# A change to a kernel

A Trainium2 kernel in raw Bass. Each change is traced through the code before it is run; then its result is given, and at the end why.

## The kernel

This version passes the check below. Parts that the changes do not touch are left out, as marked.

~~~python
from contextlib import ExitStack
import concourse.bass as bass
from concourse import mybir
ALU = mybir.AluOpType
ACT = mybir.ActivationFunctionType
F32 = mybir.dt.float32
F16 = mybir.dt.float16
BF16 = mybir.dt.bfloat16
AX = mybir.AxisListType
P = 128
B = 4
T = 512
C = 64
S = T + C
D = 1024
KD = D // P
HD = 96
KV = 4
G = 4
H = KV * G
TT = T // P
ST = TT + 1
QC = 3
# ... lines 24 to 26 left out
AREA = 186368
# ... lines 28 to 30 left out
EV = 16
I = 2752
QI = I // B
GU = 11
GU_LAST = 2 * QI - (GU - 1) * P
DN = 2
# ... lines 37 to 40 left out
MAGIC = 1.5 * 2.0 ** 23
TILES = B * TT
NUNIT = GU + DN
def unit_shape(n):
    return (P if n < GU - 1 else GU_LAST, D) if n < GU else (P, I)
# ... lines 46 to 51 left out
CUT = 11 * P
HALF = QC * D // 2
# ... lines 54 to 61 stand in the diff
def out_units(kv):
    return [("WO", kv, t, h) for h in range(2) for t in range(TT)]
# ... lines 64 to 69 stand in the diff
    if b == B:
        side = labelled(b - 1, (SCALES + o[2][2:6], o[2][6:] + o[3])[j])
        if j == 0:
            return [], values, side
        gates = [("G", n) for n in range(FIRST_GATES)]
        return side[:1] + gates[:-1], values, side[1:2] + gates[-1:] + side[2:]
    if b == 0:
        before, first = {}, {0: LATE_KEYS, 1: q[1][:1], 2: q[1][1:2], 3: q[1][2:], 4: q[2][:1], 5: q[2][1:2],
# ... lines 78 to 84 stand in the diff
                12: o[1][6:] + q[0][:1], 13: q[0][1:2] + k[:2], 14: q[0][2:] + k[2:4], 15: k[4:] + o[2][:3]}
    else:
        then = {7: o[0][:4], 8: q[3][:1] + o[0][4:5], 9: o[0][5:] + q[3][1:2], 10: q[3][2:] + o[1][:1], 11: o[1][1:4],
                12: o[1][4:6], 13: o[1][6:], 14: o[2][:1], 15: o[2][1:2]}
    side = labelled(b - 1, before.get(j, [])) + labelled(b, first.get(j, []) + then.get(j, []))
# ... lines 90 to 126 left out
OUT_USES = [(b, kv, h) for b in range(B) for kv in range(KV) for h in range(2)]
# ... lines 128 to 146 left out
NG_UNITS = B * NUNIT
def halves_of(u):
    return 1 if u < GU else 2
def weight_units():
    g, units = 0, []
    for b in range(B):
        first, last = WEIGHTS_IN[b]
        for i in range(UNITS[b]):
            part = first + (last - first) * (i + 0.4) / UNITS[b]
# ... lines 156 to 158 left out
def split_items():
# ... lines 160 to 164 left out
    items += [(used(0, ("WO", kv, 0, h)) - 12, ("o", kv, h)) for kv in range(KV) for h in range(2)]
    return items
def staged_items():
    items = sorted(weight_units() + split_items())
    return [(0.0, i) for i in (("wv", 0), ("wv", 1), ("q", 0, 1), ("q", 0, 2))] + items
# ... lines 170 to 186 stand in the diff
PIECES = 4
TOKEN_AT = (-36.0, -26.0, -11.0, -2.0)
TOKEN_HI = (-26.5, -16.5, 9.0, 11.5)
TOKEN_TURN = (0.3, 4.5, 16.0, 20.0)
def stage_events():
    act, dve, sp = [], [], []
    done, split, lifted, kept = {0: 0.0, 1: 0.0, 2: 0.0, 3: 0.0}, 0.0, 0.0, [0.0, 0.0]
    for n, (t, i) in enumerate(STAGE):
# ... lines 195 to 206 left out
        g, halves = i[1], item_halves(i)
# ... lines 208 to 225 left out
def token_events(b):
    q = filled_at(b, ("Q", KV - 1, QC - 1))
    act, dve, pool, sp = [], [], [], []
    for t in range(TT):
        s, hi = q + TOKEN_AT[t], q + TOKEN_HI[t]
        sp += [(s - 8.0, "tokens", b, t), (q + TOKEN_TURN[t], "turn_tokens", b, t)]
# ... lines 232 to 240 stand in the diff
    pool = []
    for o in (o for step in ORDER for o in step):
        t = END[o]
        if o[0] == "S":
# ... lines 245 to 292 left out
    for n, use in enumerate(QUERY_USES):
        if direct(use):
            sp.append((filled_at(*QUERY_USES[n - 2]) + 0.3, "query_w", n))
    for n, (b, kv, h) in enumerate(OUT_USES):
# ... lines 297 to 300 left out
    b, kv, h = OUT_USES[n]
    return b, ("WO", kv, TT - 1, h)
ACT_ORDER, DVE_ORDER, POOL_ORDER, SP_ORDER = engine_events()
def splits_before(n, slot):
    return sum(1 for i, use in enumerate(QUERY_USES[:n]) if not direct(use) and i % 2 == slot)
def loads_before(use):
    n = QUERY[use]
# ... lines 308 to 313 stand in the diff
    return (None, KEYS[2 * c + 1]) if c < 2 else (0, LATE_KEYS[-1])
class Area:
    def __init__(self, nc, ctx, size):
        self.nc = nc
        ctx.enter_context(nc.sbuf_tensor("area", [P, size // 4], F32))
        self.base, self.size = nc.sbuf_base - size, size
        self.end, self.at = 0, {}
    def place(self, name, shape, dt, start):
        size = WIDTH[dt]
        for n in shape[1:]:
            size *= n
        self.at[name], self.end = start, -(-(start + size) // 32) * 32
        assert self.end <= self.size, name
        return self.nc.alloc_sbuf_tensor_at(name, shape, dt, offset=self.base + start)
    def take(self, name, shape, dt):
        return self.place(name, shape, dt, self.end)
class Kept:
    def __init__(self, nc, ctx):
        def sb(name, shape, dt):
            return ctx.enter_context(nc.sbuf_tensor(name, shape, dt))
        def sem(name):
            return ctx.enter_context(nc.semaphore(name))
        self.ident = sb("ident", [P, P], F32)
        self.minus_half = sb("minus_half", [P, TT], F32)
        self.s_w = sb("s_w", [P, B * NUNIT], F32)
        self.s_row = sb("s_row", [B * NUNIT, P], F32)
        self.w_first = sb("w_first", [P, 4 * QC * D], BF16)
        self.area = Area(nc, ctx, AREA)
# ... lines 342 to 346 left out
        self.ctx_lo = sem("ctx_lo")
        self.g_done = sem("g_done")
        self.w_out = sem("w_out")
# ... lines 350 to 353 left out
        self.s_row_up = sem("s_row_up")
def attention_tensors(area):
# ... lines 356 to 368 stand in the diff
        ("p_nat", [P, NN, 2 * S], F16),
        ("pT", [P, 2, PB, T], F16),
        ("x_acc", [P, TT, D], F32),
        ("wo2", [P, 2, 2, HALF], F16),
# ... lines 373 to 378 left out
def attention_phase(nc, ctx, x, ctxT, wqT, wkT, wvT, woT, w_gu, w_dn, x2, wq_c, wo_c, gu_q, dn_q, kept,
                    tensors, ffn):
    def sem(name):
        return ctx.enter_context(nc.semaphore(name))
    ident, minus_half, s_w, s_row = kept.ident, kept.minus_half, kept.s_w, kept.s_row
    w_first, w_first_in, x2_out = kept.w_first, kept.w_first_in, kept.x2_out
    (xc, xh, xnT, wq2, w_in, w_int, w_t, v_hi, v_lo, q2, k2, p_f, p_nat, pT, x_acc, wo2, o2, o3, stats, small) = tensors
    xnT_hi, xnT_lo = xnT[:, 0:KD, :], xnT[:, KD:2 * KD, :]
# ... lines 387 to 393 stand in the diff
    w_amax, w_inv = small[:, 40:42], small[:, 42:43]
    ps_g, ps_s = kept.ps_g, kept.ps_s
    ps_o = ctx.enter_context(nc.psum_tensor("ps_o", [P, 512], F32))
    x_lo_s, ctx_lo, g_done, pv_done, acc_done = kept.x_lo_s, kept.ctx_lo, kept.g_done, kept.pv_done, kept.acc_done
    w_out, w_turned, w_stored, s_row_up = kept.w_out, kept.w_turned, kept.w_stored, kept.s_row_up
    consts = sem("consts")
    dconsts = sem("dconsts")
    x_in = [sem(f"x_in{t}") for t in range(TT)]
    acc_in = sem("acc_in")
    ctx_in_s = sem("ctx_in_s")
    w_in_s = [sem(f"w_in_s{i}") for i in range(2)]
    e_in = [sem(f"e_in{i}") for i in range(2)]
    e_up = sem("e_up")
    e_out = sem("e_out")
    h_up = sem("h_up")
# ... lines 409 to 431 left out
    ctx_hi = sem("ctx_hi")
    v_up = sem("v_up")
    v_done = sem("v_done")
# ... lines 435 to 438 left out
    def bank(use):
        return ps_g[AT[use] % NG]
    def filled(eng, use):
        eng.wait_ge(g_done, AT[use] + 1)
    def evacuated(eng, use):
        kind = use[1][0]
        if kind == "WO":
            eng.wait_ge(acc_done, ADDED[use] + 1)
        elif kind == "ST":
            eng.wait_ge(s_row_up, 1)
        elif kind == "V":
            eng.wait_ge(v_done, VALUE[use] + 1)
        else:
            eng.wait_ge(ev_lo, SPLIT[use] + 1)
    def tile_no(b, t):
# ... lines 454 to 459 stand in the diff
        return xh[:, t % 2, :]
    def head(b, j):
# ... lines 462 to 467 left out
        kv, g = group_of(j)
# ... lines 469 to 471 left out
    def scores(t):
        return ps_s[t % 2][:, 0:S]
    def staged(eng, n):
        eng.wait_ge(w_in_s[n % 2], (n // 2 + 1) * EV)
# ... lines 476 to 482 stand in the diff
        kind, *a = STAGE[n][1]
        if kind == "wv":
            cols = slice(a[0] * HALF, (a[0] + 1) * HALF)
            return wv_hi[:, cols], wv_lo[:, cols]
        if kind == "q":
# ... lines 488 to 503 stand in the diff
    def queries_ready(eng, b, kv, g):
        src = None if b == 0 and kv == 0 else (b - 1 if kv == 0 else b)
        if g == G - 1:
            eng.wait_ge(q_moved, (head(b, 0) // G + kv + 1) * QC * EV)
        else:
            evacuated(eng, (src, ("Q", kv, g)))
    def sync(sp):
        def stage(n):
            if n >= 2:
# ... lines 513 to 519 stand in the diff
            elif kind == "wv":
                rows, cols, src = P, HALF, wvT[:, a[0] * HALF:(a[0] + 1) * HALF]
            elif kind == "q":
# ... lines 523 to 529 stand in the diff
            if kind == "q":
                slot = (a[0] * QC + a[1]) % 2
# ... lines 532 to 542 left out
        def out_w(n):
            _, kv, h = OUT_USES[n]
            filled(sp, out_done(n - 2))
            sp.wait_ge(wo_kept[h], KV * EV)
# ... lines 547 to 553 stand in the diff
            sp.dma_start(dst.rearrange("(p m) e -> p (m e)", m=4), w_t[:, at:at + width]).then_inc(w_stored[k % 2], EV)
        def tokens(b, t):
# ... lines 556 to 562 stand in the diff
            sp.wait_ge(x_lo_s, tile_no(b, t) + 1)
            if b is not None and t == 0:
# ... lines 565 to 574 stand in the diff
            sp.dma_start(x_acc[:], x[b * T:(b + 1) * T, :].rearrange("(t p) d -> p t d", p=P)).then_inc(acc_in, EV)
        def turn_p(b, j, t):
# ... lines 577 to 581 left out
        def move_q(b, kv):
            evacuated(sp, (b, ("Q", kv, QC - 1)))
            for c in range(QC):
                sp.dma_start(q2[32 * c:32 * c + 32, kv % 2, :, G - 1, :], q2[HD:P, kv % 2, :, c, :]).then_inc(
                    q_moved, EV)
        def move_k(b):
# ... lines 588 to 590 left out
            for c in range(QC):
                sp.dma_start(k2[32 * c:32 * c + 32, :, G - 1, :], k2[HD:P, :, c, :]).then_inc(k_moved, EV)
        def move_o(b, kv):
            sp.wait_ge(o_lo_s, head(b, kv * G + HEADS.index(G - 1)) + 1)
            for c in range(QC):
                sp.dma_start(o2[HD:P, kv % 2, :, c, :], o3[32 * c:32 * c + 32, :, :]).then_inc(o_moved, EV)
        def store_x(b, h):
            sp.wait_ge(acc_done, ADDED[b, ("WO", KV - 1, TT - 1, h)] + 1)
            c = slice(h * 512, (h + 1) * 512)
            sp.dma_start(x2[b * T:(b + 1) * T, c].rearrange("(t p) d -> p t d", p=P), x_acc[:, :, c]).then_inc(
# ... lines 601 to 607 stand in the diff
            sp.dma_start(w_first[:, first * D:end * D].rearrange("p (n e) -> p n e", e=D // 4),
                         gu_q[first:end].rearrange("u (i p) e -> p (u i) e", p=P)).then_inc(w_first_in, EV)
        run = {"stage": stage, "cache": cache, "query_w": query_w, "out_w": out_w, "keep": keep,
               "tokens": tokens, "turn_tokens": turn_tokens, "context": context, "residual": residual,
               "turn_p": turn_p, "move_q": move_q, "move_k": move_k,
               "move_o": move_o, "store_x": store_x, "first_gates": first_gates, **ffn["sync"](sp)}
# ... lines 614 to 619 stand in the diff
        tokens(None, 3)
        sp.dma_start(early_wq, wqT[0, :, 0:D]).then_inc(e_in[0], EV)
# ... lines 622 to 634 left out
    def gpsimd(pool):
# ... lines 636 to 644 left out
        def tokens_lo(b, t, h):
            lo, x, hi = [a[:, o + h * 512:o + (h + 1) * 512] for a, o in
                         ((halves(b, t), D), (token_tile(b, t), 0), (halves(b, t), 0))]
            if h == 0:
                pool.wait_ge(x_hi_s, tile_no(b, t) + 1)
# ... lines 650 to 659 stand in the diff
            pool.wait_ge(inv_done, tile(b, j, t) + 1)
            nc.gpsimd.tensor_scalar(f, f, inv_sum[:, j % 2, t:t + 1], P_UP, ALU.mult, ALU.mult).then_inc(p_scaled, 1)
        def chances_lo(b, j, t):
            f, h = p_f[:, tile(b, j, t) % NF, :], p_nat[:, t % NN, :]
            pool.wait_ge(p_high, tile(b, j, t) + 1)
            nc.gpsimd.tensor_tensor(h[:, S + C:2 * S], f[:, 0:T], h[:, 0:T], ALU.subtract)
            nc.gpsimd.tensor_tensor(h[:, S:S + C], f[:, T:S], h[:, T:S], ALU.subtract).then_inc(p_low, 1)
        run = {"power": power, "tokens_lo": tokens_lo, "context_lo": context_lo, "scaled": chances_scaled, "low": chances_lo,
               **ffn["gpsimd"](pool)}
# ... lines 669 to 674 stand in the diff
            run[what](*a)
    def tensor(pe):
# ... lines 677 to 679 left out
        def three(o, pairs, first, last):
            for i, (l_hi, l_lo, r_hi, r_lo) in enumerate(pairs):
                nc.tensor.matmul(o, l_hi, r_hi, start=(first and i == 0), stop=False)
                nc.tensor.matmul(o, l_hi, r_lo, start=False, stop=False)
                mm = nc.tensor.matmul(o, l_lo, r_hi, start=False, stop=(last and i == len(pairs) - 1))
            if last:
                mm.then_inc(g_done, 1)
        def chunks(part, n):
            return range(part * KD // n, (part + 1) * KD // n)
        def k_proj(use, part, n):
            b, (_, q, h, *_) = use
            if part == 0:
# ... lines 692 to 698 stand in the diff
            ws = [(c, slice(c * QC * P + q * P, c * QC * P + (q + 1) * P)) for c in chunks(part, n)]
            three(o, [(wk_hi[:, w], wk_lo[:, w], xnT_hi[:, c, s], xnT_lo[:, c, s]) for c, w in ws],
                  part == 0, part == n - 1)
        def v_proj(use, part, n):
            b, (_, s) = use
# ... lines 704 to 717 stand in the diff
        def q_proj(use, part, n):
            b, (_, kv, q) = use
            slot = (kv * QC + q) % 2
            if part == 0:
# ... lines 722 to 727 left out
                if kv == 0 and q == 0:
                    for t in range(TT):
                        pe.wait_ge(xn_turned[t], EV if b is None else b * EV + 2 * EV)
# ... lines 731 to 735 left out
        def out_proj(use, part, n):
            b, (_, kv, t, h) = use
            if t == 0 and h == 0:
                pe.wait_ge(o_lo_s, head(b, (kv + 1) * G))
                pe.wait_ge(o_moved, (b * KV + kv + 1) * QC * EV)
            if t == 0:
                if b:
                    pe.wait_ge(wo_in[h], ((b - 1) * KV + kv + 1) * EV)
# ... lines 744 to 750 left out
        def turn_scales(use, part, n):
            pe.wait_ge(w_small, smalls(B * NUNIT, 0))
            claim(use)
            nc.tensor.transpose(bank(use)[0:B * NUNIT, 0:P], s_w[:], ident[:]).then_inc(g_done, 1)
        def score_tile(b, j, t):
            kv, g = group_of(j)
            if t == 0:
                queries_ready(pe, b, kv, g)
                if kv == G - 1:
                    pe.wait_ge(k_moved, (b + 1) * QC * EV)
# ... lines 761 to 767 left out
            for i, (l, hl) in enumerate(((qh, 0), (qh, 1), (ql, 0))):
                nc.tensor.matmul(o[:, 0:T], l, k2[0:HD, hl, kv, 0:T], start=(i == 0), stop=(i == 2))
                mm = nc.tensor.matmul(o[:, T:S], l, k2[0:HD, hl, kv, T:S], start=(i == 0), stop=(i == 2))
            mm.then_inc(s_done, 1)
        def pv_tile(b, j, t):
            kv = j // G
            if t == 0:
                if j == 0:
                    evacuated(pe, values_use(b))
                if head(b, j):
                    pe.wait_ge(o_lo_s, head(b, j))
                for i in range(TT):
# ... lines 780 to 787 stand in the diff
                mm.then_inc(pv_done, 1)
        unit = {"K": k_proj, "V": v_proj, "Q": q_proj, "WO": out_proj, "ST": turn_scales}
        pe.wait_ge(consts, 3)
        pe.wait_ge(dconsts, 3)
# ... lines 792 to 795 left out
        for step in ORDER:
            for kind, b, *a in step:
# ... lines 798 to 805 left out
                else:
                    u, part = a
                    unit[u[0]]((b, u), part, parts(u))
    def scalar(act):
        DOWN = 1.0 / W_UP
        def w_split(n):
# ... lines 812 to 821 left out
            nc.scalar.activation(split_to(n)[0], split_from(n), ACT.Copy, scale=W_UP).then_inc(h_up, 1)
        def early_split(i):
            act.wait_ge(e_in[i], EV)
            hi, src = ((wq2[:, 0, 0, :], early_wq), (wk_hi, early_wk))[i]
            nc.scalar.activation(hi, src, ACT.Copy, scale=W_UP).then_inc(e_up, 1)
        def lift(g, h):
# ... lines 828 to 834 stand in the diff
            filled(act, use)
            if u[0] == "ST":
                nc.scalar.activation(s_row[:], bank(use)[0:B * NUNIT, 0:P], ACT.Copy).then_inc(s_row_up, 1)
            elif u[0] == "Q":
                nc.scalar.activation(q2[:, u[1] % 2, 0, u[2], :], bank(use)[:], ACT.Copy,
                                     scale=DOWN * SCALE).then_inc(ev_hi, 1)
            elif u[0] == "K":
                _, c, h, *_ = u
                nc.scalar.activation(k2[:, 0, c, h * (S // 2):(h + 1) * (S // 2)], bank(use)[:, 0:S // 2], ACT.Copy,
# ... lines 844 to 855 stand in the diff
            if n >= NF:
# ... lines 857 to 859 left out
        def chances_hi(b, j, t):
# ... lines 861 to 866 left out
            nc.scalar.activation(p_nat[:, t % NN, 0:S], p_f[:, tile(b, j, t) % NF, :], ACT.Copy).then_inc(p_high, 1)
        def out_hi(b, j):
# ... lines 869 to 872 left out
            if g == G - 1 and head(b, j) >= G:
                act.wait_ge(o_moved, (head(b, j) // G) * QC * EV)
            nc.scalar.activation(out_rows(j)[0], ps_o[0:HD, :], ACT.Copy, scale=1.0 / P_UP).then_inc(o_hi_s, 1)
        def tokens_hi(b, t):
            act.wait_ge(ln_y, tile_no(b, t) + 1)
# ... lines 878 to 893 stand in the diff
        tokens_hi(None, 2)
        tokens_hi(None, 3)
        evac(None, PRO[0])
# ... lines 897 to 907 left out
    def vector(dve):
        DOWN = 1.0 / W_UP
        def w_split(n):
            hi, lo = split_to(n)
            dve.wait_ge(h_up, split_no(n))
            nc.vector.scalar_tensor_tensor(lo, split_from(n), W_UP, hi, ALU.mult, ALU.subtract).then_inc(h_out, 1)
        def early_split(i):
            dve.wait_ge(e_up, i + 1)
            hi, lo, src = ((wq2[:, 0, 0, :], wq2[:, 0, 1, :], early_wq), (wk_hi, wk_lo, early_wk))[i]
            nc.vector.scalar_tensor_tensor(lo, src, W_UP, hi, ALU.mult, ALU.subtract).then_inc(e_out, 1)
        def norm_stats(b, t):
            first = tile_no(b, t) * 4
            dve.wait_ge(x_in[t], EV if b is None else b * EV + 2 * EV)
            for h in range(2):
                nc.vector.bn_stats(stats[:, h, :], token_tile(b, t)[:, h * 512:(h + 1) * 512]).then_inc(ln_st, 1)
            dve.wait_ge(ln_st, first + 2)
            dve.nop(nofuse=True)
            nc.vector.bn_aggr(mean_var[:, t, :], stats[:]).then_inc(ln_st, 1)
            dve.wait_ge(ln_st, first + 3)
            nc.vector.tensor_scalar(var_eps[:, t:t + 1], mean_var[:, t, 1:2], EPS, None, ALU.add).then_inc(ln_st, 1)
        def norm_tokens(b, t):
            dve.wait_ge(ln_pow, tile_no(b, t) + 1)
            nc.vector.tensor_scalar(token_tile(b, t), token_tile(b, t), mean_var[:, t, 0:1], rstd[:, t:t + 1],
                                    ALU.subtract, ALU.mult).then_inc(ln_y, 1)
        def evac(b, u):
# ... lines 933 to 943 stand in the diff
                _, kv, q = u
                nc.vector.scalar_tensor_tensor(q2[:, kv % 2, 1, q, :], bank(use)[:], DOWN * SCALE,
                                               q2[:, kv % 2, 0, q, :], ALU.mult, ALU.subtract).then_inc(ev_lo, 1)
            else:
                _, c, h, *_ = u
                s = slice(h * (S // 2), (h + 1) * (S // 2))
                nc.vector.scalar_tensor_tensor(k2[:, 1, c, s], bank(use)[:, 0:S // 2], DOWN, k2[:, 0, c, s],
                                               ALU.mult, ALU.subtract).then_inc(ev_lo, 1)
# ... lines 952 to 958 left out
        def out_lo(b, j):
            hi, lo = out_rows(j)
            dve.wait_ge(o_hi_s, head(b, j) + 1)
            nc.vector.scalar_tensor_tensor(lo, ps_o[0:HD, :], 1.0 / P_UP, hi, ALU.mult, ALU.subtract).then_inc(
                o_lo_s, 1)
# ... lines 964 to 976 stand in the diff
            dve.wait_ge(w_small, smalls(g, halves))
            if halves == 2:
                nc.vector.tensor_tensor(w_amax[0:rows, 0:1], w_amax[0:rows, 0:1], w_amax[0:rows, 1:2],
                                        ALU.max).then_inc(w_small, 1)
                dve.wait_ge(w_small, smalls(g, 3))
            nc.vector.tensor_scalar(s, w_amax[0:rows, 0:1], 1.0 / QMAX, S_MIN, ALU.mult, ALU.max).then_inc(w_small, 1)
            dve.wait_ge(w_small, smalls(g + 1, -1))
            nc.vector.reciprocal(w_inv[0:rows, :], s).then_inc(w_small, 1)
        def round_off(g, h):
            n = ITEM["w", g]
# ... lines 987 to 993 stand in the diff
            rows, _ = unit_part(g, h)
            at, width = turned_to(k)
            dve.wait_ge(w_out, k + 1)
# ... lines 997 to 999 left out
            nc.vector.transpose(w_t[0:rows, at:at + width].rearrange("p (m k c) -> p m k c", m=4, c=32),
                                w_int[0:rows, 0:width].rearrange("p (k c m) -> p m k c", c=32, m=4)).then_inc(w_turned, 1)
        def add_out(b, u):
            use = (b, u)
            _, kv, t, h = u
# ... lines 1005 to 1009 left out
            xs = x_acc[:, t, h * 512:(h + 1) * 512]
            nc.vector.scalar_tensor_tensor(xs, bank(use)[:], 1.0 / (W_UP * W_UP), xs, ALU.mult,
                                           ALU.add).then_inc(acc_done, 1)
# ... lines 1013 to 1019 stand in the diff
        run["begin"]()
# ... lines 1021 to 1043 left out
def ffn_phase(nc, ctx, x2, s_d, gu_q, dn_q, kept, out):
    NR = 4
# ... lines 1046 to 1051 left out
    def sem(name):
        return ctx.enter_context(nc.semaphore(name))
    place, at = kept.area.place, kept.area.at
    w_first, w_first_in, minus_half = kept.w_first, kept.w_first_in, kept.minus_half
    w_gu0 = w_first[:, 0:GU * D].rearrange("p (n e) -> p n e", n=4 * GU)
    x_ln = place("x_ln", [P, D], F32, at["xc"])
    x_int = place("x_int", [P, D], BF16, kept.area.end)
# ... lines 1059 to 1066 stand in the diff
    g_sb = place("g_sb", [P, 2, 512], F32, kept.area.end)
    u_sb = place("u_sb", [P, 2, 512], F32, kept.area.end)
    h_sb = place("h_sb", [P, I], F32, kept.area.end)
# ... lines 1070 to 1076 stand in the diff
    rstd = sb("rstd2", [P, 1], F32)
    x_max = sb("x_max", [P, 1], F32)
# ... lines 1079 to 1117 left out
    def sync_steps(sp):
        def ln_tile(t):
# ... lines 1120 to 1126 stand in the diff
            if isinstance(t, int) and t == 0:
                sp.wait_ge(kept.pv_done, B * H)
# ... lines 1129 to 1131 left out
        def x_transpose(t):
            sp.wait_ge(x_q, t + 2)
            first = isinstance(t, int) and t < 2
            if not first:
                sp.wait_ge(gu_done, t * NUSE)
            elif t == 1:
                sp.wait_ge(kept.pv_done, B * H)
            sp.nop(nofuse=True)
# ... lines 1140 to 1146 stand in the diff
            if q == 3:
                sp.wait_ge(kept.w_turned, turned)
                sp.wait_ge(kept.pv_done, B * H)
            for parity in range(2):
                sp.wait_ge(kept.w_stored[parity], stores_before(turned, parity) * EV)
            first, end = i * GU // PIECES, (i + 1) * GU // PIECES
            sp.dma_start(w_gu[:, ((q - 1) * GU + first) * 4:((q - 1) * GU + end) * 4, :],
                         gu_q[q * GU + first:q * GU + end].rearrange("u (i p) e -> p (u i) e", p=P)).then_inc(gu_in[q], EV)
# ... lines 1155 to 1157 left out
        def scales_in():
# ... lines 1159 to 1161 left out
            for q in range(B):
                sp.dma_start(s_gu[:, q * GU:(q + 1) * GU, :], rows[q, 0:GU, :].partition_broadcast(P)).then_inc(
                    s_gu_in[q], EV)
            for q in range(B):
                sp.dma_start(s_dn[:, q * DN * P:(q + 1) * DN * P].rearrange("p (u c) -> p u c", u=DN),
                             rows[q, GU:NUNIT, :].partition_broadcast(P)).then_inc(s_dn_in[q], EV)
        return {"ln_tile": ln_tile, "res_tile": res_tile, "x_transpose": x_transpose, "load_gates": load_gates,
                "scales_out": scales_out, "scales_in": scales_in}
    def sync(sp):
# ... lines 1171 to 1180 left out
        def load_down(q):
            c, n = q % 2, B * DN // 2
            first = q // 2 * n
            sp.dma_start(w_dn[:, c, first * 4:(first + n) * 4, :],
                         dn_q[c, first:first + n].rearrange("u (i p) e -> p (u i) e", p=P)).then_inc(dn_in[q], EV)
# ... lines 1186 to 1211 left out
    def gate_group(pe, t, n, x):
# ... lines 1213 to 1216 left out
        for k in range(KD):
            mm = nc.tensor.matmul(ps_gu[n % NR][:, 0:nb * 32], x[:, k, :], w[:, n0:n0 + nb, k * 32:(k + 1) * 32],
                                  start=(k == 0), stop=(k == KD - 1))
        mm.then_inc(gu_done, 1)
# ... lines 1221 to 1229 left out
    def tensor(pe):
        first_gate = tensor_steps(pe)
        def gates(t):
# ... lines 1233 to 1235 left out
        def down(t, first=False):
            pe.wait_ge(h_turned, t * EV + EV)
            for h in range(2):
                pe.wait_ge(d_read, t * 2 + (h + 1))
                for c in range(IC):
# ... lines 1241 to 1243 left out
                    mm = nc.tensor.matmul(ps_d[h][:], hT[0:rows, c, :],
                                          w_dn[0:rows, c // KC, 16 * h:16 * h + 16, c % KC * 32:(c % KC + 1) * 32],
                                          start=(c == 0), stop=(c == IC - 1))
                mm.then_inc(d_done, 1)
# ... lines 1248 to 1256 left out
    def scalar(act):
# ... lines 1258 to 1262 left out
        def gates(t):
# ... lines 1264 to 1269 left out
    def vector_steps(dve):
        def x_stats(t):
            s = t * NX
            dve.wait_ge(ln_in, t * EV + EV)
            for h in range(2):
                nc.vector.bn_stats(stats[:, h, :], x_ln[:, h * 512:(h + 1) * 512]).then_inc(x_small, 1)
            dve.wait_ge(x_small, s + 2)
            dve.nop(nofuse=True)
            nc.vector.bn_aggr(mean_var[:], stats[:]).then_inc(x_small, 1)
            dve.wait_ge(x_small, s + 3)
            nc.vector.tensor_scalar(var_eps[:], mean_var[:, 1:2], EPS, None, ALU.add).then_inc(x_small, 1)
        def x_norm(t):
# ... lines 1282 to 1286 left out
            nc.vector.tensor_reduce(x_max[:], x_ln[:], AX.X, ALU.max, apply_absolute_value=True).then_inc(x_small, 1)
# ... lines 1288 to 1291 left out
        def x_quant(t, turned=None):
# ... lines 1293 to 1307 left out
    def vector(dve):
# ... lines 1309 to 1338 left out
        def gates(t, nxt=None, turned=None, first=False):
# ... lines 1340 to 1354 left out
        def h_part(t, turned=None):
# ... lines 1356 to 1386 left out
        gates(0, first=True)
# ... lines 1388 to 1406 left out
def kernel_program(nc, x, ctxT, wqT, wkT, wvT, woT, w_gu, w_dn, out):
# ... lines 1408 to 1413 left out
    with ExitStack() as ctx:
        kept = Kept(nc, ctx)
# ... lines 1416 to 1419 left out
        with nc.Block() as block:
            @block.sync
            def _(sp):
# ... lines 1423 to 1425 left out
            def _(pool):
# ... lines 1427 to 1429 left out
            def _(pe):
# ... lines 1431 to 1433 left out
            def _(act):
# ... lines 1435 to 1437 left out
            def _(dve):
                attention[4](dve)
                ffn[4](dve)
def kernel(**inputs):
# ... lines 1442 to 1448 left out
    rows = [[kv * G * HD + (c * HD + i if i < HD else 3 * HD + 32 * c + i - HD) for c in range(QC) for i in range(P)]
            for kv in range(KV)]
# ... lines 1451 to 1459 left out
    gate, up, down = f("L0_ffn_w_gate"), f("L0_ffn_w_up"), f("L0_ffn_w_down")
    part = lambda w, q, a, e: w[q * QI + a:q * QI + e]
# ... lines 1462 to 1470 left out
~~~

## The check

Each version is built for the chip and then run in the instruction-level simulator with its race detector on. The run must end, and the outputs must be finite and agree with the reference within bounds. A version can fail by a data race, a semaphore race, a deadlock, NaN or inf, wrong values, a read of memory that it has not written, or a refusal by the build. The simulator fills memory that was never written with NaN and refuses most reads of bytes that still belong to an earlier tile.

## Change 1, to the kernel above

~~~diff
--- before.py
+++ after.py
@@ -54,8 +54,9 @@
 UNITS = (5, 17, 17, 13)
 WEIGHTS_IN = ((0.45, 1.0), (0.0, 1.0), (0.0, 1.0), (0.0, 0.75))
 KEYS = [("K", c, h) for c in range(QC) for h in range(2)]
-VALUES = [("V", ST - 1)] + [("V", s) for s in range(TT)]
-PRO = VALUES + [("Q", 0, 0), ("Q", 0, 1)] + KEYS[:2] + [("Q", 0, 2)] + KEYS[2:4]
+VALUES = [("V", s) for s in range(TT)]
+PAIR = ("V", TT)
+PRO = [PAIR] + VALUES + [("Q", 0, 0), ("Q", 0, 1)] + KEYS[:2] + [("Q", 0, 2)] + KEYS[2:4]
 SCALES = [("ST",)]
 FIRST_GATES = 4
 LATE_KEYS = [(*u, 0) for u in KEYS[4:]]
@@ -64,6 +65,7 @@
 def side_work(s):
     b, j = divmod(s, H)
     q = [[("Q", kv, c) for c in range(QC)] for kv in range(KV)]
+    pair = [PAIR] if b % 2 == 0 else []
     o = [out_units(kv) for kv in range(KV)]
     v, k = VALUES, KEYS
     values = [("PV", *divmod(s - 2, H), t) for t in range(ST)] if 2 <= s < B * H + 2 else []
@@ -78,7 +80,7 @@
                              6: q[2][2:] + o[0][:1]}
     else:
         before = {0: o[2][3:6], 1: o[2][6:], 3: o[3][:1], 4: o[3][1:4], 5: o[3][4:]}
-        first = {0: q[1][:1], 1: v[:2], 2: v[2:], 3: q[1][1:], 4: q[2][:1], 6: q[2][1:]}
+        first = {0: q[1][:1], 1: pair + v[:2 - len(pair)], 2: v[2 - len(pair):], 3: q[1][1:], 4: q[2][:1], 6: q[2][1:]}
     if b < B - 1:
         a = 1 if b == 0 else 0
         then = {7: o[0][a:5], 8: q[3][:1] + o[0][5:6] + q[3][1:2], 9: o[0][6:] + q[3][2:], 10: o[1][:3], 11: o[1][3:6],
@@ -170,17 +172,30 @@
 STAGE = staged_items()
 ITEM = {i: n for n, (_, i) in enumerate(STAGE)}
 FIRST = 4
+def weight_table():
+    at = [n for n, (_, i) in enumerate(STAGE) if i[0] == "w"]
+    table = []
+    for q in range(B):
+        down = [k for k in range(NUNIT) if at[q * NUNIT + k] % 2 == 0][-DN:]
+        gates, downs = iter(range(GU)), iter(range(GU, NUNIT))
+        table += [(q, next(downs if k in down else gates)) for k in range(NUNIT)]
+    return table
+UNIT = weight_table()
+def halves_at(g):
+    return halves_of(UNIT[g][1])
 def item_halves(i):
-    return halves_of(i[1] % NUNIT) if i[0] == "w" else 1
+    return halves_at(i[1]) if i[0] == "w" else 1
 def lifts(g, half=0):
-    return sum(halves_of(i % NUNIT) for i in range(g)) + half + 1
+    return sum(halves_at(i) for i in range(g)) + half + 1
 def split_no(n):
     return sum(1 for _, i in STAGE[:n + 1] if i[0] != "w")
 def smalls(g, k):
-    return sum(2 * halves_of(i % NUNIT) + 1 for i in range(g)) + k
-TURNS = [(g, h) for g in range(NG_UNITS) for h in range(halves_of(g % NUNIT))]
+    return sum(2 * halves_at(i) + 1 for i in range(g)) + k
+TURNS = [(g, h) for g in range(NG_UNITS) for h in range(halves_at(g))]
 def wide(k):
-    return halves_of(TURNS[k][0] % NUNIT) == 2
+    return halves_at(TURNS[k][0]) == 2
+def gates_turned(q):
+    return TURNS.index((UNIT.index((q, GU - 1)), 0)) + 1
 def stores_before(k, parity):
     return (k - parity + 1) // 2
 LAND, LATE, KEPT, TURN = 6.0, 5.0, 8.0, 6.0
@@ -232,9 +247,10 @@
         dve += [(s, "stats", b, t), (s + 8.0, "norm", b, t)]
         pool += [(s + 2.5, "power", b, t), (hi + 2.5, "tokens_lo", b, t, 0), (hi + 4.5, "tokens_lo", b, t, 1)]
         act.append((hi, "tokens_hi", b, t))
-    sp.append((q + 15.0, "context", b))
-    act.append((q + 24.0, "context_hi", b))
-    pool.append((q + 25.5, "context_lo", b))
+    for i in range(2 if b % 2 else 1):
+        sp.append((q + 15.0 + 9.0 * i, "context", b, i))
+        act.append((q + 24.0 + 9.0 * i, "context_hi", b, i))
+        pool.append((q + 25.5 + 9.0 * i, "context_lo", b, i))
     return act, dve, pool, sp
 def engine_events():
     act, dve, sp = stage_events()
@@ -308,6 +324,10 @@
     return sum(1 for i, u in enumerate(QUERY_USES[:n]) if direct(u) and i % 2 == n % 2)
 def values_use(b):
     return (None if b == 0 else b), VALUES[-1]
+def pair_use(b):
+    return (None if b < 2 else 2), PAIR
+def contexts(b, i=0):
+    return b + 1 + b // 2 + i + 2 if b is not None else i + 1
 def keys_use(b, c):
     if b:
         return b - 1, KEYS[2 * c + 1]
@@ -356,13 +376,13 @@
     shapes = (
         ("xc", [P, 2, D], F32),
         ("xh", [P, 2, 2 * D], F16),
-        ("xnT", [P, 2 * KD, S], F16),
+        ("xnT", [P, 2 * KD, S + C], F16),
         ("wq2", [P, 2, 2, D], F16),
-        ("w_in", [P, 2, I], F32),
+        ("w_in", [P, I + HALF], F32),
         ("w_int", [P, CUT], BF16),
         ("w_t", [P, 2 * D], BF16),
-        ("v_hi", [P, ST, KV, HD], F16),
-        ("v_lo", [P, ST, KV, HD], F16),
+        ("v_hi", [P, ST + 1, KV, HD], F16),
+        ("v_lo", [P, ST + 1, KV, HD], F16),
         ("q2", [P, 2, 2, G, T], F16),
         ("k2", [P, 2, KV, S], F16),
         ("p_f", [P, NF, S], F32),
@@ -387,7 +407,7 @@
     wk_hi, wk_lo, wv_hi, wv_lo = [w_first[:, i * 3072:(i + 1) * 3072].bitcast(F16) for i in range(4)]
     early = pT[:].rearrange("p j m t -> p (j m t)").bitcast(F32)
     early_wk, early_wq = early[:, 0:3072], early[:, 3072:3072 + D]
-    ctx_in = xc[:, 0, 0:KD * C].rearrange("p (k c) -> p k c", k=KD)
+    ctx_in, ctx_in2 = [xc[:, i, 0:KD * C].rearrange("p (k c) -> p k c", k=KD) for i in range(2)]
     mean_var = small[:, 0:8].rearrange("p (t c) -> p t c", t=TT)
     var_eps, rstd = small[:, 8:12], small[:, 12:16]
     sums, inv_sum, neg_max = [small[:, a:a + 8].rearrange("p (j t) -> p j t", j=2) for a in (16, 24, 32)]
@@ -454,6 +474,8 @@
         return t if b is None else (b + 1) * TT + t
     def token_tile(b, t):
         return x_acc[:, t, :] if b is None else xc[:, t % 2, :]
+    def context_tile(b, i):
+        return ctx_in2 if b is None and i else ctx_in
     def halves(b, t):
         if b is None and t >= 2:
             return p_nat[:].rearrange("p n s -> p (n s)")[:, (t - 2) * 2 * D:(t - 1) * 2 * D]
@@ -476,7 +498,7 @@
     def freed(eng, n):
         kind, *a = STAGE[n][1]
         if kind == "w":
-            eng.wait_ge(w_out, lifts(a[0], halves_of(a[0] % NUNIT) - 1))
+            eng.wait_ge(w_out, lifts(a[0], halves_at(a[0]) - 1))
         else:
             eng.wait_ge(h_out, split_no(n))
     def split_to(n):
@@ -488,16 +510,18 @@
             slot = (a[0] * QC + a[1]) % 2
             return wq2[:, slot, 0, :], wq2[:, slot, 1, :]
         return wo2[:, a[1], 0, :], wo2[:, a[1], 1, :]
+    def slot_of(n):
+        return w_in[:, I:] if n % 2 else w_in[:, 0:I]
     def split_from(n):
-        return w_in[:, n % 2, 0:split_to(n)[0].shape[-1]]
+        return slot_of(n)[:, 0:split_to(n)[0].shape[-1]]
     def use_of(n):
         kind, *a = STAGE[n][1]
         if kind == "q":
             return (None if a[0] == 0 else 0), ("Q", *a)
         return 0, ("WO", a[0], 0, a[1])
     def unit_part(g, h):
-        rows, cols = unit_shape(g % NUNIT)
-        return rows, slice(h * CUT, min((h + 1) * CUT, cols)) if g % NUNIT >= GU else slice(0, cols)
+        rows, cols = unit_shape(UNIT[g][1])
+        return rows, slice(h * CUT, min((h + 1) * CUT, cols)) if halves_at(g) == 2 else slice(0, cols)
     def turned_to(k):
         g, h = TURNS[k]
         return (0, CUT) if wide(k) else ((k % 2) * D, D)
@@ -513,7 +537,7 @@
                 freed(sp, n - 2)
             kind, *a = STAGE[n][1]
             if kind == "w":
-                q, u = divmod(a[0], NUNIT)
+                q, u = UNIT[a[0]]
                 rows, cols = unit_shape(u)
                 src = (w_gu[q * 2 * QI + u * P:q * 2 * QI + u * P + rows, :] if u < GU
                        else w_dn[q * DN * P + (u - GU) * P:q * DN * P + (u - GU + 1) * P, :])
@@ -523,7 +547,7 @@
                 rows, cols, src = P, D, wqT[a[0], :, a[1] * D:(a[1] + 1) * D]
             else:
                 rows, cols, src = P, HALF, woT[a[0], :, a[1] * HALF:(a[1] + 1) * HALF]
-            sp.dma_start(w_in[0:rows, n % 2, 0:cols], src).then_inc(w_in_s[n % 2], EV)
+            sp.dma_start(slot_of(n)[0:rows, 0:cols], src).then_inc(w_in_s[n % 2], EV)
         def cache(n):
             kind, *a = STAGE[n][1]
             freed(sp, n)
@@ -547,7 +571,7 @@
             sp.dma_start(wo2[:, h, :, :], wo_c[kv, h]).then_inc(wo_in[h], EV)
         def keep(k):
             g, h = TURNS[k]
-            q, u = divmod(g, NUNIT)
+            q, u = UNIT[g]
             at, width = turned_to(k)
             dst = gu_q[q * GU + u] if u < GU else dn_q[h, q * DN + (u - GU)]
             sp.wait_ge(w_turned, k + 1)
@@ -556,7 +580,7 @@
             if b is not None:
                 sp.wait_ge(x_lo_s, tile_no(b, t) - 1)
                 if t == 0:
-                    sp.wait_ge(ctx_lo, b + 1)
+                    sp.wait_ge(ctx_lo, contexts(b) - 1)
             row = t * P if b is None else (b + 1) * T + t * P
             sp.dma_start(token_tile(b, t), x[row:row + P, :]).then_inc(x_in[t], EV)
         def turn_tokens(b, t):
@@ -565,10 +589,11 @@
                 filled(sp, (b, ("Q", KV - 1, QC - 1)))
             sp.nop(nofuse=True)
             sp.dma_start_transpose(xnT[:, :, t * P:(t + 1) * P], halves(b, t)).then_inc(xn_turned[t], EV)
-        def context(b):
+        def context(b, i=0):
             if b is not None:
                 sp.wait_ge(x_lo_s, tile_no(b, 2) + 1)
-            sp.dma_start(ctx_in, ctxT[0 if b is None else b + 1]).then_inc(ctx_in_s, EV)
+                sp.wait_ge(ctx_lo, contexts(b, i) - 1)
+            sp.dma_start(context_tile(b, i), ctxT[(0 if b is None else b + 1) + i]).then_inc(ctx_in_s, EV)
         def residual(b):
             sp.wait_ge(x2_out, b * 2 * EV)
             sp.wait_ge(x_lo_s, TT)
@@ -601,7 +626,7 @@
                 x2_out, EV)
         def first_gates(i):
             filled(sp, values_use(B - 1))
-            turned = TURNS.index((GU - 1, 0)) + 1
+            turned = gates_turned(0)
             for parity in range(2):
                 sp.wait_ge(w_stored[parity], stores_before(turned, parity) * EV)
             first, end = i * GU // PIECES, (i + 1) * GU // PIECES
@@ -614,6 +639,7 @@
         tokens(None, 0)
         context(None)
         stage(0)
+        context(None, 1)
         tokens(None, 1)
         stage(1)
         tokens(None, 2)
@@ -650,10 +676,10 @@
             ins = nc.gpsimd.tensor_tensor(lo, x, hi, ALU.subtract)
             if h:
                 ins.then_inc(x_lo_s, 1)
-        def context_lo(b):
-            n = 1 if b is None else b + 2
-            pool.wait_ge(ctx_hi, n)
-            nc.gpsimd.tensor_tensor(xnT_lo[:, :, T:S], ctx_in, xnT_hi[:, :, T:S], ALU.subtract).then_inc(
+        def context_lo(b, i=0):
+            cols = slice(T + i * C, S + i * C)
+            pool.wait_ge(ctx_hi, contexts(b, i))
+            nc.gpsimd.tensor_tensor(xnT_lo[:, :, cols], context_tile(b, i), xnT_hi[:, :, cols], ALU.subtract).then_inc(
                 ctx_lo, 1)
         def chances_scaled(b, j, t):
             f = p_f[:, tile(b, j, t) % NF, :]
@@ -669,6 +695,8 @@
         context_lo(None)
         for t in range(TT):
             power(None, t)
+            if t == 0:
+                context_lo(None, 1)
             tokens_lo(None, t, 0)
             tokens_lo(None, t, 1)
         for _, what, *a in POOL_ORDER:
@@ -692,7 +720,7 @@
                 if q == 0 and h == 0:
                     pe.wait_ge(e_out, 2)
                 if q == 0 and h == 1:
-                    pe.wait_ge(ctx_lo, 1 if b is None else b + 2)
+                    pe.wait_ge(ctx_lo, contexts(b))
                 claim(use)
             o = bank(use)[:, 0:S // 2]
             s = slice(h * (S // 2), (h + 1) * (S // 2))
@@ -704,14 +732,15 @@
             if b is None:
                 if part == 0 and s < TT:
                     pe.wait_ge(xn_turned[s], EV)
-                elif s == ST - 1:
-                    pe.wait_ge(ctx_lo, 1)
+                elif s == TT:
+                    pe.wait_ge(ctx_lo, contexts(None, 1))
                     freed(pe, ITEM["wv", part])
+            elif part == 0 and s == TT:
+                pe.wait_ge(ctx_lo, contexts(b - 1, 1))
             if part == 0:
                 claim(use)
-            rows = P if s < TT else C
-            o = bank(use)[0:rows, 0:KV * HD]
-            t = slice(s * P, s * P + rows)
+            o = bank(use)[:, 0:KV * HD]
+            t = slice(s * P, s * P + P)
             ws = [(c, slice(c * KV * HD, (c + 1) * KV * HD)) for c in chunks(part, n)]
             three(o, [(xnT_hi[:, c, t], xnT_lo[:, c, t], wv_hi[:, w], wv_lo[:, w]) for c, w in ws],
                   part == 0, part == n - 1)
@@ -780,8 +809,9 @@
                     pe.wait_ge(p_turned[i], (head(b, j) + 1) * EV)
             o = ps_o[0:HD, :]
             p = pT[:, j % 2, :, :]
-            nc.tensor.matmul(o, v_lo[:, t, kv, :], p[:, t, :], start=(t == 0), stop=False)
-            mm = nc.tensor.matmul(o, v_hi[:, t, kv, :], p[:, t, :], start=False, stop=(t == TT))
+            row = t if t < TT else TT + b % 2
+            nc.tensor.matmul(o, v_lo[:, row, kv, :], p[:, t, :], start=(t == 0), stop=False)
+            mm = nc.tensor.matmul(o, v_hi[:, row, kv, :], p[:, t, :], start=False, stop=(t == TT))
             if t < TT:
                 nc.tensor.matmul(o, v_hi[:, t, kv, :], p[:, ST + t, :], start=False, stop=False)
             else:
@@ -828,7 +858,7 @@
             n = ITEM["w", g]
             rows, cols = unit_part(g, h)
             act.wait_ge(w_small, smalls(g + 1, 0))
-            w = w_in[0:rows, n % 2, cols]
+            w = slot_of(n)[0:rows, cols]
             nc.scalar.activation(w, w, ACT.Copy, bias=MAGIC, scale=w_inv[0:rows, :]).then_inc(w_up, 1)
         def evac(b, u):
             use = (b, u)
@@ -844,12 +874,14 @@
                                      scale=DOWN).then_inc(ev_hi, 1)
             else:
                 s = u[1]
-                rows = P if s < TT else C
-                src = bank(use)[0:rows, 0:KV * HD].rearrange("p (k d) -> p k d", k=KV)
-                ins = nc.scalar.activation(v_hi[0:rows, s, :, :], src, ACT.Copy)
-                if s == TT:
-                    ins = nc.scalar.activation(v_hi[rows:2 * rows, s, :, :], src, ACT.Copy)
-                ins.then_inc(v_up, 1)
+                src = bank(use)[:, 0:KV * HD].rearrange("p (k d) -> p k d", k=KV)
+                if s < TT:
+                    nc.scalar.activation(v_hi[:, s, :, :], src, ACT.Copy).then_inc(v_up, 1)
+                else:
+                    for i in range(2):
+                        for rows in (slice(0, C), slice(C, P)):
+                            ins = nc.scalar.activation(v_hi[rows, TT + i, :, :], src[i * C:i * C + C], ACT.Copy)
+                    ins.then_inc(v_up, 1)
         def chances(b, j, t):
             n = tile(b, j, t)
             act.wait_ge(mx_done, n + 1)
@@ -878,16 +910,18 @@
             if b is not None:
                 act.wait_ge(xn_turned[(t - 2) % TT], b * EV + (2 * EV if t >= 2 else EV))
             nc.scalar.activation(halves(b, t)[:, 0:D], token_tile(b, t), ACT.Copy).then_inc(x_hi_s, 1)
-        def context_hi(b):
-            act.wait_ge(ctx_in_s, EV if b is None else (b + 2) * EV)
+        def context_hi(b, i=0):
+            act.wait_ge(ctx_in_s, contexts(b, i) * EV)
             if b is not None:
-                filled(act, values_use(b))
-            nc.scalar.activation(xnT_hi[:, :, T:S], ctx_in, ACT.Copy).then_inc(ctx_hi, 1)
+                filled(act, keys_use(b, QC - 1))
+                filled(act, pair_use(b))
+            nc.scalar.activation(xnT_hi[:, :, T + i * C:S + i * C], context_tile(b, i), ACT.Copy).then_inc(ctx_hi, 1)
         run = {"split": w_split, "lift": lift, "evac": evac, "exp": chances, "high": chances_hi, "out_hi": out_hi,
                "tokens_hi": tokens_hi, "context_hi": context_hi}
         act.wait_ge(dconsts, 3)
         context_hi(None)
         w_split(0)
+        context_hi(None, 1)
         tokens_hi(None, 0)
         w_split(1)
         tokens_hi(None, 1)
@@ -933,11 +967,15 @@
             use = (b, u)
             if u[0] == "V":
                 s = u[1]
-                rows = P if s < TT else C
+                src = bank(use)[:, 0:KV * HD].rearrange("p (k d) -> p k d", k=KV)
                 dve.wait_ge(v_up, VALUE[use] + 1)
-                nc.vector.tensor_tensor(v_lo[0:rows, s, :, :],
-                                        bank(use)[0:rows, 0:KV * HD].rearrange("p (k d) -> p k d", k=KV),
-                                        v_hi[0:rows, s, :, :], ALU.subtract).then_inc(v_done, 1)
+                if s < TT:
+                    ins = nc.vector.tensor_tensor(v_lo[:, s, :, :], src, v_hi[:, s, :, :], ALU.subtract)
+                else:
+                    for i, rows in enumerate((slice(0, C), slice(C, P))):
+                        ins = nc.vector.tensor_tensor(v_lo[0:C, TT + i, :, :], src[rows], v_hi[rows, TT + i, :, :],
+                                                      ALU.subtract)
+                ins.then_inc(v_done, 1)
                 return
             dve.wait_ge(ev_hi, SPLIT[use] + 1)
             if u[0] == "Q":
@@ -964,13 +1002,14 @@
         def tile_scale(g, h):
             n = ITEM["w", g]
             rows, cols = unit_part(g, h)
-            halves = halves_of(g % NUNIT)
-            s = s_w[0:rows, g:g + 1]
+            halves = halves_at(g)
+            q, u = UNIT[g]
+            s = s_w[0:rows, q * NUNIT + u:q * NUNIT + u + 1]
             if h == 0:
                 staged(dve, n)
                 if g:
                     dve.wait_ge(w_up, lifts(g) - 1)
-            nc.vector.tensor_reduce(w_amax[0:rows, h:h + 1], w_in[0:rows, n % 2, cols], AX.X, ALU.max,
+            nc.vector.tensor_reduce(w_amax[0:rows, h:h + 1], slot_of(n)[0:rows, cols], AX.X, ALU.max,
                                     apply_absolute_value=True).then_inc(w_small, 1)
             if h < halves - 1:
                 return
@@ -987,7 +1026,7 @@
             rows, cols = unit_part(g, h)
             dve.wait_ge(w_up, lifts(g, h))
             dve.wait_ge(w_turned, TURNS.index((g, h)))
-            nc.vector.tensor_scalar(w_int[0:rows, 0:cols.stop - cols.start], w_in[0:rows, n % 2, cols], MAGIC, None,
+            nc.vector.tensor_scalar(w_int[0:rows, 0:cols.stop - cols.start], slot_of(n)[0:rows, cols], MAGIC, None,
                                     ALU.subtract).then_inc(w_out, 1)
         def turn(g, h):
             k = TURNS.index((g, h))
@@ -1013,7 +1052,7 @@
         run = {"split": w_split, "stats": norm_stats, "norm": norm_tokens, "evac": evac, "max": row_max,
                "invert": invert, "out_lo": out_lo, "scale": tile_scale, "round": round_off, "turn": turn, "add": add_out,
                **ffn["vector"](dve)}
-        nc.vector.memset(v_lo[C:P, TT, :, :], 0.0).then_inc(dconsts, 1)
+        nc.vector.memset(v_lo[C:P, TT:, :, :], 0.0).then_inc(dconsts, 1)
         nc.vector.memset(w_int[:].bitcast(F32), 0.0).then_inc(dconsts, 1)
         nc.vector.memset(w_t[:].bitcast(F32), 0.0).then_inc(dconsts, 1)
         nc.vector.memset(s_w[:], 1.0)
@@ -1059,8 +1098,8 @@
     xT0 = place("xT0", [P, KD, P], BF16, kept.area.end)
     assert kept.area.end <= at["xh"]
     w_gu = place("w_gu_sb", [P, (B - 1) * GU * 4, KD * 32], BF16, at["xh"])
-    assert kept.area.end <= at["v_lo"]
-    s_gu = place("s_gu", [P, B * GU, P], F32, at["v_lo"])
+    assert kept.area.end <= at["q2"]
+    s_gu = place("s_gu", [P, B * GU, P], F32, kept.area.end)
     s_dn = place("s_dn", [P, D], F32, kept.area.end)
     x_res = place("x_res", [P, D], F32, kept.area.end)
     xT = place("xT", [P, KD, P], BF16, kept.area.end)
@@ -1070,7 +1109,7 @@
     h_int = place("h_int", [P, IC * P], BF16, kept.area.end)
     hT = place("hT", [P, IC, P], BF16, kept.area.end)
     w_dn = place("w_dn_sb", [P, 2, B * DN * 4, CUT // 4], BF16, kept.area.end)
-    assert at["w_dn_sb"] <= at["x_acc"] and kept.area.end <= at["stats"]
+    assert at["w_dn_sb"] <= at["x_acc"] and kept.area.end <= AREA
     stats = sb("stats2", [P, 2, 6], F32)
     mean_var = sb("mean_var2", [P, 2], F32)
     var_eps = sb("var_eps2", [P, 1], F32)
@@ -1120,7 +1159,7 @@
             if isinstance(t, int) and t == 0:
                 sp.wait_ge(kept.x2_out, EV * 2)
                 sp.wait_ge(kept.x_lo_s, B * TT)
-                sp.wait_ge(kept.ctx_lo, B)
+                sp.wait_ge(kept.ctx_lo, contexts(B - 2))
             sp.wait_ge(x_q, t + 1)
             sp.dma_start(x_ln[:], x2[bass.ds(t * P, P), :]).then_inc(ln_in, EV)
         def res_tile(t):
@@ -1140,7 +1179,7 @@
             sp.dma_start_transpose((xT0 if first and t == 0 else xT)[:], x_int[:]).then_inc(x_turned, EV)
         def load_gates(q, i):
             sp.wait_ge(kept.g_done, AT[B - 1, ("Q", KV - 1, QC - 1)] + 1)
-            turned = TURNS.index((q * NUNIT + GU - 1, 0)) + 1
+            turned = gates_turned(q)
             if q >= 2:
                 turned = len(TURNS)
                 sp.wait_ge(kept.w_out, turned)
~~~

### Trace

1. Hunks in order.
- `VALUES` loses the context block and `PAIR = ("V", TT)` appears. `PRO` begins with it. `side_work` adds the pair at even b, step j = 1.
- `weight_table`, `UNIT`, `halves_at` and `gates_turned` reorder gate and down units over the staged items.
- Events: one `context` for even b, two for odd b, on SP, ACT and Pool.
- `pair_use` and `contexts` are added.
- Shapes: `xnT` +C columns, `w_in` becomes one row of `I + HALF`, `v_hi` and `v_lo` +1 row.
- `ctx_in2` in `xc[:, 1]`, `context_tile`, `slot_of`, and the use of `UNIT` in stage, keep, scale, round and lift.
- Waits on `ctx_lo` and `ctx_in_s` use `contexts`. Prologues of SP, ACT and Pool gain a second context.
- `v_proj`, `pv_tile` and the V evacuations handle a 128-row pair. The memset covers `TT:`.
- FFN placement: `s_gu` after `w_gu`, two asserts changed, `gates_turned` in the loads.

2. Are the context counts right? `contexts(None, 0)` = 1, `(None, 1)` = 2, `(0, 0)` = 3, `(1, 0)` = 4, `(1, 1)` = 5, `(2, 0)` = 6. The events make two in the prologue, then 1, 2, 1, so six in all. `ln_tile` waits for `contexts(B - 2)` = 6. K for b = 0, 1, 2 waits 3, 4, 6; the pair at b = 2 waits `contexts(1, 1)` = 5. The numbers agree.

3. Is the right batch loaded? The prologue reads `ctxT[0]` and `ctxT[1]`; b = 0 reads 1 for keys; b = 1 reads 2 and 3; b = 2 reads 3. The pair columns are T to T + 128 = 512 to 640, and `xnT` is 640 wide. Batches 0 and 1 use `v` rows 4 and 5 from the prologue, and 2 and 3 use rows 4 and 5 from the pair at b = 2. `row = TT + b % 2` selects them.

4. Can `xnT` context columns be overwritten early? `context_hi(b)` waits for `keys_use(b, QC - 1)` and `pair_use(b)`. For b = 0 those are the late keys and (None, PAIR); for b = 1 (0, K last) and (None, PAIR); for b = 2 (1, K last) and (2, PAIR). Every reader of these columns is covered.

5. The V evacuation of the pair: ACT writes `v_hi[0:64]` and `[64:128]` of row TT + i from `src[i * 64:i * 64 + 64]`. DVE subtracts PSUM rows 64 to 127 and `v_hi` rows 64 to 127 for i = 1, writing `v_lo[0:64]`. One input is PSUM and one SBUF, both at the same start. Rows 64 to 127 of both `v_lo` blocks are zeroed by `v_lo[C:P, TT:, :, :]`. Legal and fully written.

6. Does `w_in` hold what it is given? Even slots hold 2752 floats, odd slots 1536. `wv` and `WO` items need 1536, q and gates 1024. A down unit needs 2752 and `weight_table` takes only positions with `at[...] % 2 == 0`. Each `q` has 13 items, two of them down units, so two even positions are needed; the spacing depends on partly hidden lists. Scales go to column `q * NUNIT + u` and `keep` uses the same `UNIT`, so order does not corrupt destinations. `stores_before(gates_turned(q))` includes all earlier turns.

7. Space. `xnT` grows 2048 bytes, `v_hi` and `v_lo` 768 each, and `w_in` shrinks from 22016 to 17152, that is 4864. The net is −1280. Counted from `xh`: `xnT` ends at 28672, `wq2` 36864, `w_in` 54016, `w_int` 56832, `w_t` 60928, `v_hi` 65536, `v_lo` 70144. `w_gu` takes 67584, below `q2` at 70144, so that assert holds. `s_gu` then ends at 90112, `s_dn` 94208, `x_res` 98304, `xT` 100352, `g_sb` and `u_sb` 108544, `h_sb` 119552. With IC = 22, `h_int` and `hT` end at 130816 and `w_dn` at 175872, or 184064 from `xc`, below 186368 if `xc` is first.

8. `at["w_dn_sb"] <= at["x_acc"]` needs NF + NN. `x_acc` is 95744 + 18432 + 2304(NF + NN), taking PB = 9. The old assert against `stats` passed; with seven tiles `stats` would have been about 182784, below 184064, so there are at least eight. Eight gives 132608, above 130816. `w_dn` can now reach into `stats` and `small`, whose last uses lie in the attention phase; the waits ahead of `load_down` are left out.

9. The q = 3 gate load covers 45056 to 67584, part of `w_in`, then `w_int`, `w_t`, `v_hi` and the start of `v_lo`. Its waits on `w_turned`, the stores and `pv_done` at B·H cover those. The q = 2 load waits for every `w_out` through `len(TURNS)`.

10. Now the prologue load, with semaphore values. SP issues `context(None)` with `.then_inc(ctx_in_s, EV)`, then `stage(0)` (n = 0, so no `freed` wait), then `context(None, 1)` with the same `.then_inc(ctx_in_s, EV)`. In `context` the waits stand under `if b is not None:`, so none applies. Both transfers are in flight on one semaphore. ACT runs `context_hi(None)`, which waits `contexts(None, 0) * EV` = 16, then reads `ctx_in` in `xc[:, 0]`.

11. Can the second transfer meet that 16? The Trainium skill's page on DMA says that completion is not FIFO per issuing engine, that each participating engine posts its own +1, and that two DMAs in flight sharing a semaphore can pass a wait before the first has landed; it asks for one semaphore per in-flight slot. Here the second load can supply some of the 16 while `ctx_in` is not yet fully written. Nothing makes SP hold the second load until ACT's wait or the first completion: `stage(0)` increments another semaphore.

12. Do the later contexts share this? `context(1, 1)` waits `ctx_lo` at 4, so `(1, 0)` has been consumed first. `context(0, 0)` waits `ctx_lo` at 2. They are ordered. The old prologue had a single context load, so the fault is new, and the distinct `x_in[t]` and `e_in[i]` do not help it.

13. Deadlock in the prologue? ACT does context 0, split 0, context 1; Pool does context 0, `power(None, 0)`, context 1, then token work. `power` depends on DVE statistics, not on ACT's second context. No cycle appears. For b = 1, SP's second load waits on Pool's first context, whose ACT input needs only SP's first load, the past keys and the pair.

14. Weighing: arithmetic, columns and space close on the printed lines. The fault met first is the wait for 16 on `ctx_in_s`, which increments from two unordered loads can meet at the very start. Unsafe data in `ctx_in` would follow from it. The forecast is a semaphore race.

Verdict before the run: it fails with a semaphore race (chance of passing: 14 in 100).

### Result

The version failed with a semaphore race.

~~~text
SemaphoreRace: Activation (I-10590) waits for semaphore $154 ctx_in_s >= 16, which can be met by SP (I-87) (incremented it to 16) and also by SP (I-89) (incremented it to 32): on hardware the wait may pass after either.
~~~

## Trying a fix

Steps 10 and 11 found this fault. I-87 and I-89 are the loads of `context(None)` and `context(None, 1)`, raising `ctx_in_s` to 16 and 32; I-10590 is the first wait in `context_hi(None)`. SP must hold the second load until the first has landed.

~~~diff
--- before.py
+++ after.py
@@ -640,4 +640,5 @@
         context(None)
         stage(0)
+        sp.wait_ge(ctx_in_s, EV)
         context(None, 1)
         tokens(None, 1)
~~~

SP's wait puts every increment of the second load after the 16 that Activation counts, so that load can no longer meet the first wait. Totals stay at 16 and 32, and later context loads are already ordered through `ctx_lo`. The first load needs nothing from another engine, so no cycle arises. The remaining risk lies in faults the early stop hid: parity of down units in left-out lists, and the moved feed-forward tensors over the attention area. Chance of passing: 75 in 100.

The patched version passed the check.

The run confirms that the added `sp.wait_ge(ctx_in_s, EV)` clears the race with no deadlock or wrong value behind it; the patched version was not run on a chip. It cures the fault and keeps the whole change. It gives up the overlap of the two prologue context loads, and SP's later loads queue behind the wait. "SP must hold the second load" is too strong: a semaphore of its own for that load would also do.

## Why change 1 failed

The rule that decides the case is in the Trainium skill's DMA page: two DMAs in flight on one semaphore can fill a count before the first has landed. An increment that a wait did not count is safe if it is ordered after that wait, or after the increments that the wait counted; the patch supplies the second order.

Before the change the prologue had a single context load. The next one waited for `x_lo_s` at 7, a count that needs tokens which SP loads only after `tokens(0, 0)` has waited for `ctx_lo` at 1. By the same page a chip could be harmed: ACT could read stale bytes of `ctx_in`. That is not run.

The trace in hindsight. Steps 10 and 11 decided it. The recounts hold: six contexts, `ctx_lo` targets 3, 4 and 6 for the keys, a net −1280 bytes, and 184064 against 186368. Step 1 is loose where it says that `side_work` adds the pair at even b: the branch for b = 0 does not use `pair`, so it is added at b = 2 alone, as steps 2 and 3 take it. Step 8 rests on a guess at PB and on unprinted shapes behind `stats`; step 13 rests on the left-out body of `power`, and step 6 leaves the even positions open. The patched version's pass settles the build asserts and the deadlock doubt of step 13 for that version, and shows no fault in the step 9 overlays there.

To carry over. When a change adds a second DMA on a semaphore where some wait counts only the first, check that its issue is ordered after that wait or after the first DMA has landed, or give it a semaphore of its own; another DMA issued between them gives no such order.
